# A change to a kernel

A Trainium2 kernel in raw Bass. Each change is traced through the code before it is run; then its result is given, and at the end why.

## The inputs

From the reference program:

~~~python
kernel_name = 'mk_conv_preact_d1_conv_nhwc256_65b4f3'
_drawn_inputs = setup_inputs
def setup_inputs(seed: int = 0):
    np.random.seed(seed)
    _w = jnp.asarray
    def _rec_inputs():
        import jax
        import jax.numpy as jnp
        _gk = jax.random.key(seed)
        x = -0.000125 + 0.9999 * jax.random.normal(jax.random.fold_in(_gk, 1), (2, 256, 256, 256), jnp.float32)
        return x
    x = _rec_inputs()
    def _L0_conv_setup():
        import jax, jax.numpy as jnp
        import numpy as np
        import math
        K = 3
        PAD = 1
        S = 2
        HEADS = 8
        def _unfold(z, k, pad, s):
            B, C, H, W = z.shape
            zp = jnp.pad(z, ((0, 0), (0, 0), (pad, pad), (pad, pad)))
            oh = (H + 2 * pad - k) // s + 1
            ow = (W + 2 * pad - k) // s + 1
            ri = jnp.arange(oh)[:, None] * s + jnp.arange(k)[None, :]
            rj = jnp.arange(ow)[:, None] * s + jnp.arange(k)[None, :]
            p = zp[:, :, ri, :]
            p = p[:, :, :, :, rj]
            cols = jnp.transpose(p, (0, 1, 3, 5, 2, 4)).reshape(B, C * k * k, oh * ow)
            return cols
        def _fold(cols, out_size, k, pad, s):
            B, Ckk, L = cols.shape
            C = Ckk // (k * k)
            Ho, Wo = out_size
            oh = (Ho + 2 * pad - k) // s + 1
            ow = (Wo + 2 * pad - k) // s + 1
            patches = cols.reshape(B, C, k, k, oh, ow)
            zp = jnp.zeros((B, C, Ho + 2 * pad, Wo + 2 * pad), cols.dtype)
            for ki in range(k):
                for kj in range(k):
                    zp = zp.at[:, :, ki:ki + oh * s:s, kj:kj + ow * s:s].add(patches[:, :, ki, kj])
            return zp[:, :, pad:pad + Ho, pad:pad + Wo]
        key = jax.random.key(seed)
        k1, k2, k3, k4 = jax.random.split(key, 4)
        B, H, W, C = (2, 256, 256, 256)
        kk = K * K
        x = jax.random.normal(k1, (B, H, W, C), dtype=jnp.float32)
        attn_w = jax.random.normal(k2, (K ** 4 * HEADS, C), dtype=jnp.float32) * 0.02
        attn_b = jnp.zeros((K ** 4 * HEADS,), dtype=jnp.float32)
        fan_out = kk * C
        conv_w = jax.random.normal(k3, (kk * C, C), dtype=jnp.float32) * math.sqrt(2.0 / fan_out)
        proj_w = jax.random.normal(k4, (C, C), dtype=jnp.float32) * 0.02
        proj_b = jnp.zeros((C,), dtype=jnp.float32)
        return {'x': x, 'attn_w': attn_w, 'attn_b': attn_b, 'conv_w': conv_w, 'proj_w': proj_w, 'proj_b': proj_b}
    _L0_conv_all = _L0_conv_setup()
    _L0_conv_in = {k: v for k, v in _L0_conv_all.items() if k in ('attn_w', 'attn_b', 'conv_w', 'proj_w', 'proj_b', )}
    del _L0_conv_all
    return {
        "x": x,
        "L0_conv_attn_w": _L0_conv_in["attn_w"],
        "L0_conv_attn_b": _L0_conv_in["attn_b"],
        "L0_conv_conv_w": _L0_conv_in["conv_w"],
        "L0_conv_proj_w": _L0_conv_in["proj_w"],
        "L0_conv_proj_b": _L0_conv_in["proj_b"],
    }
def setup_inputs(seed=0):
    import zlib
    import numpy as np
    out = dict(_drawn_inputs(seed))
    spreads = {'L0_conv_attn_b': (0.0, 2.0), 'L0_conv_proj_b': (0.0, 0.1)}
    factors = {'L0_conv_attn_w': 28.246}
    for name, (base, spread) in spreads.items():
        noise = np.random.default_rng([zlib.crc32(name.encode()), seed]).standard_normal(out[name].shape)
        drawn = base * np.exp(spread * noise) if base else spread * noise
        out[name] = jnp.asarray(drawn.astype(out[name].dtype))
    for name, factor in factors.items():
        out[name] = (out[name] * factor).astype(out[name].dtype)
    return out
~~~

## The kernel

This version passes the check below.

~~~python
from contextlib import ExitStack
import concourse.bass as bass
from concourse import mybir
from concourse.alu_op_type import AluOpType as ALU
F32 = mybir.dt.float32
F32R = mybir.dt.float32r
ACT = mybir.ActivationFunctionType
AX = mybir.AxisListType
B, H, W, C = 2, 256, 256, 256
P = 128
HEADS, HD, Q = 8, 32, 9
GROUPS, GC = 32, 8
J = 128
NT = B * J
AHEAD = 6
BODY = 60
PF = 3 * HEADS
NF = 3 * PF
NA = Q * NF
NG, GT, GR = 10, 13, 26
KP = Q * (GT + 1)
YR = NG * GR
BANKS = ((0, 3), (3, 6), (6, 8), (8, 10))
EV = (2, 3, 5, 7, 9)
VD = 16 * NG
AD = 16 * (GT + 1)
SM = 6
SCR = 128 * 664
ODD = P + 1
KJ_AT = (1, 2, 0)
W_DMAS = 4
ZEROED = 7
EPS = 1e-5
SCALE = HD ** -0.5
STAT_W = 32
STAT_TILES = 2 * W // STAT_W
STAT_STEPS = 9
STAT_DONE = STAT_STEPS * B
class At:
    def __init__(self, i, c):
        self.i, self.c = i, c
    def __add__(self, n):
        return At(self.i, self.c + n)
def lin(t, k, m=0):
    return k * t + m if isinstance(t, int) else (BODY * k) * t.i + (k * t.c + m)
def pairs(t, k, m=0):
    return k * (t // 2) + m if isinstance(t, int) else (BODY // 2 * k) * t.i + (k * (t.c // 2) + m)
def ring(t, n):
    return (t if isinstance(t, int) else t.c) % n
def image(t):
    return (t if isinstance(t, int) else t.c) // J
def present(t):
    return (not isinstance(t, int)) or 0 <= t < NT
def is_first(t):
    return isinstance(t, int) and t % J == 0
def is_last(t):
    return isinstance(t, int) and t % J == J - 1
def run(eng, step):
    for t in range(-AHEAD, 2):
        step(t)
    with eng.Fori(0, 120 // BODY) as i:
        for c in range(BODY):
            step(At(i, 2 + c))
    for t in range(122, 130):
        step(t)
    with eng.Fori(0, 120 // BODY) as i:
        for c in range(BODY):
            step(At(i, 130 + c))
    for t in range(250, NT + 1):
        step(t)
def build(nc, x, conv_wt, attn_wt, attn_b, proj_wt, proj_b, avg_m, ident_m, out):
    with ExitStack() as ctx:
        def sb(name, shape, dtype=F32):
            return ctx.enter_context(nc.sbuf_tensor(name, shape, dtype))
        def ps(name, shape):
            return ctx.enter_context(nc.psum_tensor(name, shape, F32))
        def sem(name):
            return ctx.enter_context(nc.semaphore(name))
        wvh = sb("wvh", [P, 2, 3, 3, C], F32R)
        wvl = sb("wvl", [P, 2, 3, 3, C], F32R)
        wah = sb("wah", [P, 2, NA], F32R)
        wal = sb("wal", [P, 2, NA], F32R)
        wph = sb("wph", [P, 2, C], F32R)
        wpl = sb("wpl", [P, 2, C], F32R)
        ab = sb("ab", [P, NA])
        pb = sb("pb", [P, C])
        ident = sb("ident", [P, P])
        gmean = sb("gmean", [P, B, GROUPS])
        vscale = sb("vscale", [P, B, 3])
        vzero = sb("vzero", [P, 1])
        cstat = sb("cstat", [P, B, 2, 2])
        pscale = sb("pscale", [P, B, 2])
        pbias = sb("pbias", [P, B, 2])
        xraw = sb("xraw", [P, 2, 2, 2, C])
        xh = sb("xh", [P, 2, 4, 2 * P + 2], F32R)
        xl = sb("xl", [P, 2, 4, 2 * P + 2], F32R)
        vtok = sb("vtok", [P, 3, Q, C])
        agvg = sb("agvg", [P, 2 * NG * (C + GR * PF)])
        tl = sb("tl", [P, NA])
        one = sb("one", [P, 2, NF])
        slab = sb("slab", [P, 2, 2 * C])
        res = sb("res", [P, 2, 2, 2 * C])
        ph = sb("ph", [P, 2, P], F32R)
        pl = sb("pl", [P, 2, P], F32R)
        sums = sb("sums", [P, 2, C])
        y3 = sb("y3", [P, 2, 3, YR])
        yh = sb("yh", [P, 2, 2, 2 * P], F32R)
        yl = sb("yl", [P, 2, 2, 2 * P], F32R)
        vg = agvg[:, 0:2 * NG * C].rearrange("p (k g c) -> p k g c", k=2, g=NG)
        ag = agvg[:, 2 * NG * C:].rearrange("p (k g r f) -> p k g r f", k=2, g=NG, r=GR)
        xt = [agvg[:, k * STAT_W * C:(k + 1) * STAT_W * C].rearrange("p (w c) -> p w c", c=C) for k in range(2)]
        wvt = vtok[:].rearrange("p k q c -> p (k q c)")[:, 0:2 * Q * C].rearrange(
            "p (a i j c) -> p a i j c", a=2, i=3, j=3)
        avgm = one[:].rearrange("p q f -> p (q f)")[:, 0:P]
        wpt = vtok[:, 2, 5:7].rearrange("p q c -> p (q c)").rearrange("p (a c) -> p a c", a=2)
        wat = y3[:].rearrange("p a j r -> p (a j r)")[:, 0:2 * NA].rearrange("p (a f) -> p a f", a=2)
        slabf = slab[:].rearrange("p e f -> p (e f)")
        sumsf = sums[:].rearrange("p k c -> p (k c)")
        resf = res[:].rearrange("p k h f -> p (k h f)")
        nb = STAT_TILES * 6
        bn = [f.rearrange("p (t k) -> p t k", k=6) for f in
              (resf[:, n * nb:(n + 1) * nb] if n < 21 else slabf[:, (n - 21) * nb:(n - 20) * nb] if n < 31 else
               sumsf[:, 0:nb] for n in range(GROUPS))]
        mv = sumsf[:, nb:nb + 2 * GROUPS].rearrange("p (g k) -> p g k", k=2)
        dev, vpart, gstd, mpart = (sumsf[:, nb + n * GROUPS:nb + (n + 1) * GROUPS] for n in range(2, 6))
        NS = B * (C + 1)
        vtf = vtok[:, 2].rearrange("p q c -> p (q c)")
        mean_c, rstd_c = (vtf[:, n * NS:(n + 1) * NS].rearrange("p (b c) -> p b c", b=B) for n in range(2))
        psv = ps("psv", [P, 2, 512])
        psc = ps("psc", [P, 2, 2, C])
        psl = ps("psl", [P, 2, 512])
        psp = ps("psp", [P, 2, C])
        psx = ps("psx", [P, 512])
        scr = nc.dram_tensor("scr_probs", (3, SCR), F32, kind="Internal").ap()
        sstat = nc.dram_tensor("scr_stat", (B, 2, C + 1), F32, kind="Internal").ap()
        s_w = sem("s_weights")
        s_w2 = sem("s_conv_weights")
        s_wh = sem("s_conv_weights_hi")
        s_wl = sem("s_conv_weights_lo")
        s_w4 = sem("s_proj_weights")
        s_wph = sem("s_proj_weights_hi")
        s_wpl = sem("s_proj_weights_lo")
        s_w3 = sem("s_logit_weights")
        s_wah = sem("s_logit_weights_hi")
        s_wal = sem("s_logit_weights_lo")
        s_zero = sem("s_zeroed")
        s_scr = sem("s_scratch_zeroed")
        s_xt = [sem("s_xt0"), sem("s_xt1")]
        s_bn = sem("s_bn")
        s_bnag = sem("s_bn_aggregated")
        s_st = sem("s_stat_vector")
        s_stp = sem("s_stat_pe")
        s_sta = sem("s_stat_act")
        s_std = sem("s_stat_stored")
        s_stl = sem("s_stat_loaded")
        s_ps = sem("s_pooled_scales_set")
        s_xl = [sem("s_x_loaded0"), sem("s_x_loaded1")]
        s_xm = sem("s_x_less_mean")
        s_xh = sem("s_x_hi")
        s_lo = sem("s_x_lo")
        s_vmm = sem("s_v_products")
        s_vev = sem("s_v_evacuated")
        s_vg = [sem("s_vg0"), sem("s_vg1")]
        s_sl = sem("s_slab_loaded")
        s_pa = sem("s_slab_summed")
        s_um = sem("s_slab_transposed")
        s_pu = sem("s_pooled_evacuated")
        s_ph = sem("s_pooled_hi")
        s_pl = sem("s_pooled_lo")
        s_l = sem("s_logits")
        s_sm = sem("s_softmax_steps")
        s_exp = sem("s_exp")
        s_as = sem("s_probs_stored")
        s_ag = [sem("s_ag0"), sem("s_ag1")]
        s_c = sem("s_combined")
        s_ye = sem("s_y_evacuated")
        s_yh = sem("s_y_hi")
        s_yl = sem("s_y_lo")
        s_pj = sem("s_projected")
        s_rl = [sem("s_res_loaded0"), sem("s_res_loaded1")]
        s_rb = sem("s_res_biased")
        s_ra = sem("s_res_added")
        s_rs = [sem("s_res_stored0"), sem("s_res_stored1")]
        def wait(eng, s, v):
            if isinstance(v, int) and v <= 0:
                return
            eng.wait_ge(s, v)
        x_rows = x.rearrange("b h w c -> (b h) w c")
        def columns(a, t):
            b = image(t)
            return a[b].rearrange("(h m) w c -> m h (w c)", m=P)[:, :, bass.ds(lin(t, 2 * C, -2 * C * J * b - C), 2 * C)]
        def column(a, b, w):
            return a[b].rearrange("(h m) w c -> m h (w c)", m=P)[:, :, w * C:(w + 1) * C]
        def res_dmas(t):
            return pairs(t, 16, 16 + (16 * image(t) if ring(t, 2) == 0 else 0))
        def move_v(eng, t, first, last):
            k, r = ring(t, 2), ring(t, 3)
            wait(eng, s_vev, lin(t, EV[-1], EV[-1]))
            for g in range(first, last):
                lo, hi = max(0, GT * g - 1), min(P, GT * g + GT)
                at = Q * (lo - (GT * g - 1))
                src = vtok[lo:hi, r].rearrange("p q c -> p (q c)")
                eng.dma_start(vg[at:at + Q * (hi - lo), k, g], src).then_inc(s_vg[k], 16)
        def y_columns(t):
            k = ring(t, 2)
            return y3[:, :, 0:2 + k:1 + k, 1:1 + 2 * P]
        block = ctx.enter_context(nc.Block())
        @block.sync
        def _(sp):
            sp.dma_start(avgm, avg_m).then_inc(s_w, 16)
            sp.dma_start(wvt, conv_wt.rearrange("(a p) i j o -> p a i j o", p=P)).then_inc(s_w2, 16)
            def stat_tiles(i):
                for k in range(2):
                    if not (isinstance(i, int) and i == 0):
                        sp.wait_ge(s_bn, 2 * i - 1 + k)
                    n = i % (W // STAT_W)
                    src = x.rearrange("b (a h) w c -> (b a) h (w c)", a=2)[
                        bass.ds((i // (W // STAT_W)) * 2 + k, 1), :, bass.ds(n * STAT_W * C, STAT_W * C)]
                    sp.dma_start(xt[k], src.rearrange("o h f -> (o h) f").rearrange(
                        "h (w c) -> h w c", c=C)).then_inc(s_xt[k], 16)
            stat_tiles(0)
            sp.dma_start(wat, attn_wt.rearrange("(a p) f -> p a f", p=P)).then_inc(s_w3, 16)
            sp.dma_start(wpt, proj_wt.rearrange("(a p) o -> p a o", p=P)).then_inc(s_w4, 16)
            sp.dma_start(ab[:], attn_b.partition_broadcast(P)).then_inc(s_w, 16)
            sp.dma_start(pb[:], proj_b.partition_broadcast(P)).then_inc(s_w, 16)
            sp.dma_start(ident[:], ident_m).then_inc(s_w, 16)
            with sp.Fori(1, B * STAT_TILES // 2) as i:
                stat_tiles(i)
            sp.wait_ge(s_st, STAT_DONE)
            sp.dma_start(sstat[:, 0:1], mean_c[0:1]).then_inc(s_std, 16)
            sp.dma_start(sstat[:, 1:2], rstd_c[0:1]).then_inc(s_std, 16)
            def load_x(t):
                k = ring(t, 2)
                wait(sp, s_lo, lin(t, 1, -1))
                for a in range(2):
                    src = x_rows[bass.ds(lin(t, 2), 2), a * P:(a + 1) * P, :].rearrange("h w c -> w h c")
                    sp.dma_start(xraw[:, k, a], src).then_inc(s_xl[k], 16)
            def store_probs(t):
                k = ring(t, 2)
                wait(sp, s_sm, lin(t, SM, SM))
                dst = bass.AP(scr.tensor, ring(t, 3) * SCR + NA, [[NA, P], [1, NA]])
                sp.dma_start(dst, tl[:]).then_inc(s_as, 16)
            def load_probs(t):
                k = ring(t, 2)
                if isinstance(t, int):
                    wait(sp, s_c, 4 * (t - 1))
                wait(sp, s_as, lin(t, 16, 16))
                for n in range(GT + 1):
                    lo, hi = max(0, 2 * n - 2), min(GR, 2 * n + 1)
                    at = ring(t, 3) * SCR + n * NA + (lo - (2 * n - 2)) * PF
                    src = bass.AP(scr.tensor, at, [[NF, Q], [GT * NA, NG], [1, (hi - lo) * PF]])
                    dst = ag[Q * n:Q * (n + 1), k, :, lo:hi].rearrange("p g r f -> p g (r f)")
                    sp.dma_start(dst, src).then_inc(s_ag[k], 16)
            load_x(0)
            load_x(1)
            sp.wait_ge(s_std, 32)
            with nc.allow_non_contiguous_dma(reason="a few statistics"):
                for b in range(B):
                    for k in range(2):
                        sp.dma_start(cstat[:, b, k, :],
                                     sstat[b, k, 1:C + 1].rearrange("(a c) -> c a", a=2)).then_inc(s_stl, 16)
                    src = bass.AP(sstat.tensor, (2 * b + 1) * (C + 1), [[2, P], [1, 3]])
                    sp.dma_start(vscale[:, b], src).then_inc(s_stl, 16)
            sp.wait_ge(s_zero, ZEROED)
            for k in range(3):
                sp.dma_start(scr[k].rearrange("(p f) -> p f", p=P),
                             agvg[:, 2 * NG * C:2 * NG * C + SCR // P]).then_inc(s_scr, 16)
            sp.wait_ge(s_scr, 48)
            def step(t):
                if present(t + 2):
                    store_probs(t + 2)
                if present(t + 1):
                    move_v(sp, t + 1, 0, NG // 2)
                if present(t + 5) and not (isinstance(t, int) and t + 5 < 2):
                    load_x(t + 5)
                if present(t + 2):
                    load_probs(t + 2)
            run(sp, step)
        @block.gpsimd
        def _(pool):
            nc.gpsimd.memset(vtf[:, 0:2 * NS], 0.0).then_inc(s_zero, 1)
            nc.gpsimd.memset(vzero[:], 0.0).then_inc(s_zero, 1)
            nc.gpsimd.memset(xh[:, :, :, P:P + 1].bitcast(F32), 0.0).then_inc(s_zero, 1)
            nc.gpsimd.memset(xl[:, :, :, P:P + 1].bitcast(F32), 0.0).then_inc(s_zero, 1)
            pool.wait_ge(s_wph, 1)
            nc.gpsimd.tensor_tensor(wpl[:], wpt, wph[:].bitcast(F32), ALU.subtract).then_inc(s_wpl, 1)
            pool.wait_ge(s_wpl, 1)
            pool.wait_ge(s_wah, 1)
            nc.gpsimd.tensor_tensor(wal[:], wat, wah[:].bitcast(F32), ALU.subtract).then_inc(s_wal, 1)
            pool.wait_ge(s_wal, 1)
            nc.gpsimd.memset(y3[:], 0.0).then_inc(s_zero, 1)
            pool.wait_ge(s_wh, 1)
            pool.wait_ge(s_wl, 1)
            nc.gpsimd.memset(vtok[:, 0, 0:Q:3], 0.0).then_inc(s_zero, 1)
            pool.wait_ge(s_st, STAT_DONE)
            pool.wait_ge(s_w, W_DMAS * 16)
            def less_mean(t):
                k = ring(t, 2)
                wait(pool, s_xl[k], pairs(t, 32, 32))
                cols = xraw[:, k].rearrange("p a r (g c) -> p (a r) g c", c=GC)
                mean = gmean[:, image(t)].unsqueeze(1).unsqueeze(3).broadcast_to([P, 4, GROUPS, GC])
                nc.gpsimd.tensor_tensor(cols, cols, mean, ALU.subtract).then_inc(s_xm, 1)
            def load_slab(t):
                b = image(t)
                wait(pool, s_pa, lin(t, 2))
                src = x[b].rearrange("(i e) w c -> i e (w c)", e=2)[:, :, bass.ds(lin(t, 2 * C, -2 * C * J * b), 2 * C)]
                pool.dma_start(slab[:], src).then_inc(s_sl, 16)
            def sum_slab(t):
                k = ring(t, 2)
                wait(pool, s_sl, lin(t, 16, 16))
                nc.gpsimd.tensor_tensor(slab[:, 0], slab[:, 0], slab[:, 1], ALU.add).then_inc(s_pa, 1)
                wait(pool, s_pl, lin(t, 1, -1))
                wait(pool, s_pa, lin(t, 2, 1))
                nc.gpsimd.tensor_tensor(sums[:, k], slab[:, 0, 0:C], slab[:, 0, C:2 * C], ALU.add).then_inc(s_pa, 1)
            def load_res(t):
                k = ring(t, 2)
                if not (isinstance(t, int) and t < 2):
                    wait(pool, s_rs[k], res_dmas(t + -2))
                if is_first(t):
                    b = image(t)
                    if b > 0:
                        pool.dma_start(res[:, k, :, 0:C], column(x, b - 1, W - 1)).then_inc(s_rl[k], 16)
                    pool.dma_start(res[:, k, :, C:2 * C], column(x, b, 0)).then_inc(s_rl[k], 16)
                else:
                    pool.dma_start(res[:, k], columns(x, t)).then_inc(s_rl[k], 16)
            def bias_res(t):
                k = ring(t, 2)
                n = 1 if isinstance(t, int) and t == 0 else 2
                wait(pool, s_rl[k], res_dmas(t))
                tile = res[:, k, :, (2 - n) * C:].rearrange("p h (w c) -> p h w c", c=C)
                nc.gpsimd.tensor_tensor(tile, tile, pb[:].unsqueeze(1).unsqueeze(1).broadcast_to([P, 2, n, C]),
                                        ALU.add).then_inc(s_rb, 1)
            def store_res(t):
                k = ring(t, 2)
                if is_first(t):
                    b = image(t)
                    if b > 0:
                        pool.dma_start(column(out, b - 1, W - 1), res[:, k, :, 0:C]).then_inc(s_rs[k], 16)
                    pool.dma_start(column(out, b, 0), res[:, k, :, C:2 * C]).then_inc(s_rs[k], 16)
                else:
                    pool.dma_start(columns(out, t), res[:, k]).then_inc(s_rs[k], 16)
            def step(t):
                if present(t):
                    load_res(t)
                if present(t + 4):
                    less_mean(t + 4)
                if present(t + 5):
                    sum_slab(t + 5)
                if present(t + 6):
                    load_slab(t + 6)
                if present(t + -1):
                    wait(pool, s_ra, lin(t, 2))
                if present(t):
                    bias_res(t)
                if present(t + -1):
                    store_res(t + -1)
            run(pool, step)
            pool.wait_ge(s_rs[0], res_dmas(NT - 2))
            pool.dma_start(res[:, 0, :, 0:C], column(x, B - 1, W - 1)).then_inc(s_rl[0], 16)
            pool.wait_ge(s_rl[0], res_dmas(NT - 2) + 16)
            nc.gpsimd.tensor_tensor(res[:, 0, :, 0:C], res[:, 0, :, 0:C],
                                    pb[:].unsqueeze(1).broadcast_to([P, 2, C]), ALU.add).then_inc(s_rb, 1)
            pool.wait_ge(s_ra, 2 * NT + 1)
            pool.dma_start(column(out, B - 1, W - 1), res[:, 0, :, 0:C]).then_inc(s_rs[0], 16)
            pool.wait_ge(s_rs[1], res_dmas(NT - 1))
            pool.wait_ge(s_rs[0], res_dmas(NT - 2) + 16)
        @block.tensor
        def _(pe):
            pe.wait_ge(s_w, W_DMAS * 16)
            for b in range(B):
                pe.wait_ge(s_st, STAT_STEPS * b + 1)
                nc.tensor.matmul(psx[:, 0:GROUPS], avgm, mpart, start=True, stop=True).then_inc(s_stp, 1)
                pe.wait_ge(s_st, STAT_STEPS * b + 5)
                nc.tensor.matmul(psx[:, 0:GROUPS], avgm, vpart, start=True, stop=True).then_inc(s_stp, 1)
            def product(t, bank, at, row, ki, n):
                k = ring(t, 2)
                first = (ODD - 1, 0, ODD)[ki]
                kj = slice(0, 2) if n == 2 else slice(2, 3)
                terms = [(x_part, w_part, a) for a in range(2)
                         for x_part, w_part in ((xl, wvh), (xh, wvl), (xh, wvh))]
                for m, (x_part, w_part, a) in enumerate(terms):
                    last = nc.tensor.matmul(psv[:, bank, at * C:(at + n) * C],
                                            x_part[:, k, 2 * a + row, first:first + P],
                                            w_part[:, a, ki, kj].rearrange("p j c -> p (j c)"),
                                            start=(m == 0), stop=(m == len(terms) - 1))
                return last
            def v_group(t, i):
                bank = (ring(t, 2) + i) % 2
                if i == 0:
                    wait(pe, s_lo, lin(t, 1, 1))
                wait(pe, s_vev, lin(t, 9, EV[i - 2]) if i >= 2 else lin(t, 9, EV[3 + i] - 9))
                if i == 0:
                    product(t, bank, 0, 0, 0, 1)
                    last = product(t, bank, 1, 0, 1, 1)
                elif i == 1:
                    last = product(t, bank, 0, 0, 2, 1)
                else:
                    last = product(t, bank, 0, 1, i - 2, 2)
                last.then_inc(s_vmm, 1)
            def logits(t):
                wait(pe, s_pl, lin(t, 1, 1))
                wait(pe, s_sm, lin(t, SM, 1 - SM))
                for n in range(2):
                    terms = [(p_part, w_part, a) for a in range(2)
                             for p_part, w_part in ((pl, wah), (ph, wal), (ph, wah))]
                    for m, (p_part, w_part, a) in enumerate(terms):
                        last = nc.tensor.matmul(psl[:, n, 0:NA // 2], p_part[:, a],
                                                w_part[:, a, n * (NA // 2):(n + 1) * (NA // 2)],
                                                start=(m == 0), stop=(m == len(terms) - 1))
                last.then_inc(s_l, 1)
            def combine(t, s):
                k = ring(t, 2)
                if s == 0:
                    wait(pe, s_vg[k], pairs(t, VD, VD))
                    wait(pe, s_ag[k], pairs(t, AD, AD))
                wait(pe, s_ye, lin(t, 4, s - 1))
                g0, g1 = BANKS[s]
                for g in range(g0, g1):
                    probs = ag[0:KP, k, g].rearrange("p r (n j) -> p n r j", n=HEADS)
                    for n in range(HEADS):
                        part = slice(HD * (n % 4), HD * (n % 4) + HD)
                        last = nc.tensor.matmul(psc[part, s % 2, n // 4, 3 * GR * (g - g0):3 * GR * (g - g0 + 1)],
                                                vg[0:KP, k, g, n * HD:(n + 1) * HD], probs[:, n],
                                                start=True, stop=True, skip_group_check=True)
                last.then_inc(s_c, 1)
            def column_products(n, h, into):
                terms = [(y_part, w_part, a) for a in range(2)
                         for y_part, w_part in ((yl, wph), (yh, wpl), (yh, wph))]
                for m, (y_part, w_part, a) in enumerate(terms):
                    last = nc.tensor.matmul(psp[:, into], y_part[:, a, 1 - n, h * P:(h + 1) * P], w_part[:, a],
                                            start=(m == 0), stop=(m == len(terms) - 1))
                return last
            def project(t, h):
                wait(pe, s_yl, lin(t, 1, 1))
                wait(pe, s_ra, lin(t, 2, h))
                for n in range(2):
                    last = column_products(n, h, n)
                last.then_inc(s_pj, 1)
            def transpose_slab(t):
                k = ring(t, 2)
                wait(pe, s_pa, lin(t, 2, 2))
                wait(pe, s_pu, lin(t, 1))
                for a in range(2):
                    last = nc.tensor.transpose(psx[:, a * P:(a + 1) * P], sums[:, k, a * P:(a + 1) * P], ident[:])
                last.then_inc(s_um, 1)
            pe.wait_ge(s_st, STAT_DONE)
            pe.wait_ge(s_wl, 1)
            pe.wait_ge(s_zero, ZEROED)
            def step(t):
                here, ahead, behind = present(t), present(t + 2), present(t + -1)
                if here:
                    combine(t, 0)
                    combine(t, 1)
                    combine(t, 2)
                    combine(t, 3)
                if behind:
                    project(t + -1, 1)
                if present(t + 4):
                    transpose_slab(t + 4)
                if present(t + 3):
                    logits(t + 3)
                if ahead:
                    v_group(t + 2, 0)
                    v_group(t + 2, 1)
                    v_group(t + 2, 2)
                if here:
                    project(t, 0)
                if ahead:
                    v_group(t + 2, 3)
                    v_group(t + 2, 4)
            run(pe, step)
            pe.wait_ge(s_yl, NT + 1)
            pe.wait_ge(s_ra, 2 * NT)
            for h in range(2):
                last = column_products(0, h, h)
            last.then_inc(s_pj, 1)
        def halves(a, k):
            lead = a[:, k]
            return bass.AP(lead.tensor, lead.offset, [list(lead.ap[0]), list(lead.ap[1]), [ODD, 2], [1, P]])
        def by_parity(k):
            return xraw[:, k].rearrange("p a r (l e) -> p (a r) e l", e=2)
        @block.scalar
        def _(act):
            act.wait_ge(s_w2, 16)
            nc.scalar.activation(wvh[:], wvt, ACT.Copy).then_inc(s_wh, 1)
            act.wait_ge(s_w4, 16)
            nc.scalar.activation(wph[:], wpt, ACT.Copy).then_inc(s_wph, 1)
            act.wait_ge(s_w3, 16)
            nc.scalar.activation(wah[:], wat, ACT.Copy).then_inc(s_wah, 1)
            for b in range(B):
                act.wait_ge(s_st, STAT_STEPS * b + 6)
                nc.scalar.activation(gstd, gstd, ACT.Sqrt).then_inc(s_sta, 1)
            def x_hi(t):
                k = ring(t, 2)
                wait(act, s_xm, lin(t, 1, 1))
                wait(act, s_vmm, lin(t, 5, -5))
                nc.scalar.activation(halves(xh, k), by_parity(k), ACT.Copy).then_inc(s_xh, 1)
            def v_out(t, i):
                k, bank = ring(t, 3), (ring(t, 2) + i) % 2
                b = image(t)
                wait(act, s_vmm, lin(t, 5, i + 1))
                if i == 2:
                    wait(act, s_vg[ring(t, 2)], pairs(t, VD))
                if i < 2:
                    for n in range(2 - i):
                        ki = 2 * i + n
                        nc.scalar.activation(vtok[:, k, 3 * ki + 1], psv[:, bank, n * C:(n + 1) * C], ACT.Copy,
                                             scale=vscale[:, b, ki:ki + 1]).then_inc(s_vev, 1)
                else:
                    ki = i - 2
                    nc.scalar.activation(vtok[:, k, 3 * ki + 2], psv[:, bank, 0:C], ACT.Copy,
                                         scale=vscale[:, b, ki:ki + 1]).then_inc(s_vev, 1)
                    nc.scalar.activation(vtok[:, (k + 1) % 3, 3 * ki], psv[:, bank, C:2 * C], ACT.Copy,
                                         scale=vzero[:] if is_last(t) else vscale[:, b, ki:ki + 1]).then_inc(s_vev, 1)
            def exp(t):
                k = ring(t, 2)
                wait(act, s_sm, lin(t, SM, 3))
                nc.scalar.activation(tl[:], tl[:], ACT.Exp, scale=SCALE).then_inc(s_exp, 1)
            def pool_out(t):
                k, b = ring(t, 2), image(t)
                wait(act, s_um, lin(t, 1, 1))
                wait(act, s_l, lin(t, 1))
                for a in range(2):
                    last = nc.scalar.activation(sums[:, k, a * P:(a + 1) * P], psx[:, a * P:(a + 1) * P], ACT.Identity,
                                                scale=pscale[:, b, a:a + 1], bias=pbias[:, b, a:a + 1])
                last.then_inc(s_pu, 1)
                wait(act, s_pu, lin(t, 1, 1))
                nc.scalar.activation(ph[:], sums[:, k].rearrange("p (a i) -> p a i", a=2), ACT.Copy).then_inc(s_ph, 1)
            def y_hi(t):
                wait(act, s_pj, lin(t, 2))
                wait(act, s_ye, lin(t, 4, 4))
                nc.scalar.activation(yh[:], y_columns(t), ACT.Copy).then_inc(s_yh, 1)
            act.wait_ge(s_ps, 3)
            act.wait_ge(s_zero, ZEROED)
            def step(t):
                here, ahead = present(t), present(t + 2)
                if present(t + 3):
                    x_hi(t + 3)
                if present(t + 1):
                    move_v(act, t + 1, NG // 2, NG)
                if here:
                    y_hi(t)
                if present(t + 4):
                    pool_out(t + 4)
                if ahead:
                    v_out(t + 2, 0)
                    v_out(t + 2, 1)
                if present(t + 3):
                    exp(t + 3)
                if ahead:
                    v_out(t + 2, 2)
                    v_out(t + 2, 3)
                    v_out(t + 2, 4)
            run(act, step)
            act.wait_ge(s_pj, 2 * NT)
            nc.scalar.activation(yh[:, :, 1], y3[:, :, 1, 1:1 + 2 * P], ACT.Copy).then_inc(s_yh, 1)
        @block.vector
        def _(dve):
            def image_stats(b):
                with dve.Fori(b * STAT_TILES // 2, (b + 1) * STAT_TILES // 2) as i:
                    for k in range(2):
                        dve.wait_ge(s_xt[k], 16 * (i + 1))
                        tile = xt[k].rearrange("p w (g c) -> p g w c", g=GROUPS)
                        for n in range(GROUPS):
                            last = nc.vector.bn_stats(
                                bn[n][:, bass.ds(2 * (i - b * STAT_TILES // 2) + k, 1)].rearrange("p a k -> p (a k)"),
                                tile[:, n])
                        last.then_inc(s_bn, 1)
                base = STAT_STEPS * b
                dve.wait_ge(s_bn, STAT_TILES * (b + 1))
                for n in range(GROUPS):
                    last = nc.vector.bn_aggr(mv[:, n], bn[n].rearrange("p t k -> p (t k)"))
                last.then_inc(s_bnag, 1)
                dve.wait_ge(s_bnag, b + 1)
                nc.vector.tensor_copy(mpart, mv[:, :, 0]).then_inc(s_st, 1)
                dve.wait_ge(s_stp, 2 * b + 1)
                nc.vector.tensor_copy(gmean[:, b], psx[:, 0:GROUPS]).then_inc(s_st, 1)
                dve.wait_ge(s_st, base + 2)
                nc.vector.tensor_tensor(dev, mpart, gmean[:, b], ALU.subtract).then_inc(s_st, 1)
                dve.wait_ge(s_st, base + 3)
                nc.vector.tensor_tensor(dev, dev, dev, ALU.mult).then_inc(s_st, 1)
                dve.wait_ge(s_st, base + 4)
                nc.vector.tensor_tensor(vpart, dev, mv[:, :, 1], ALU.add).then_inc(s_st, 1)
                dve.wait_ge(s_stp, 2 * b + 2)
                nc.vector.tensor_scalar(gstd, psx[:, 0:GROUPS], EPS, None, ALU.add).then_inc(s_st, 1)
                dve.wait_ge(s_sta, b + 1)
                nc.vector.reciprocal(gstd, gstd).then_inc(s_st, 1)
                dve.wait_ge(s_st, base + 7)
                for dst, src in ((mean_c, gmean[:, b]), (rstd_c, gstd)):
                    nc.vector.tensor_copy(dst[:, b, 1:C + 1].rearrange("p (g c) -> p g c", c=GC),
                                          src.unsqueeze(2).broadcast_to([P, GROUPS, GC])).then_inc(s_st, 1)
                dve.wait_ge(s_st, base + STAT_STEPS)
            dve.wait_ge(s_w2, 16)
            dve.wait_ge(s_wh, 1)
            nc.vector.tensor_tensor(wvl[:], wvt, wvh[:].bitcast(F32), ALU.subtract).then_inc(s_wl, 1)
            dve.wait_ge(s_zero, 1)
            for b in range(B):
                image_stats(b)
            nc.vector.memset(agvg[:], 0.0).then_inc(s_zero, 1)
            dve.wait_ge(s_stl, 16 * 3 * B)
            nc.vector.tensor_scalar(pscale[:], cstat[:, :, 1], 0.25, None, ALU.mult).then_inc(s_ps, 1)
            nc.vector.tensor_tensor(pbias[:], cstat[:, :, 0], cstat[:, :, 1], ALU.mult).then_inc(s_ps, 1)
            dve.wait_ge(s_ps, 2)
            nc.vector.tensor_scalar(pbias[:], pbias[:], -1.0, None, ALU.mult).then_inc(s_ps, 1)
            dve.wait_ge(s_w, W_DMAS * 16)
            def over_q(a):
                return a.unsqueeze(1).broadcast_to([P, Q, NF])
            def x_lo(t):
                k = ring(t, 2)
                wait(dve, s_xh, lin(t, 1, 1))
                nc.vector.tensor_tensor(halves(xl, k), by_parity(k), halves(xh, k).bitcast(F32),
                                        ALU.subtract).then_inc(s_lo, 1)
            def pooled_lo(t):
                k = ring(t, 2)
                wait(dve, s_ph, lin(t, 1, 1))
                nc.vector.tensor_tensor(pl[:], sums[:, k].rearrange("p (a i) -> p a i", a=2), ph[:].bitcast(F32), ALU.subtract).then_inc(s_pl, 1)
            def softmax_in(t):
                k = ring(t, 2)
                lg = tl[:].rearrange("p (q f) -> p q f", q=Q)
                wait(dve, s_l, lin(t, 1, 1))
                wait(dve, s_as, lin(t, 16))
                nc.vector.tensor_tensor(tl[:].rearrange("p (a f) -> p a f", a=2), psl[:, :, 0:NA // 2],
                                        ab[:].rearrange("p (a f) -> p a f", a=2), ALU.add).then_inc(s_sm, 1)
                dve.wait_ge(s_sm, lin(t, SM, 1))
                nc.vector.tensor_reduce(one[:, 0], lg.rearrange("p q f -> p f q"), AX.X, ALU.max).then_inc(s_sm, 1)
                dve.wait_ge(s_sm, lin(t, SM, 2))
                nc.vector.tensor_tensor(lg, lg, over_q(one[:, 0]), ALU.subtract).then_inc(s_sm, 1)
            def softmax_out(t):
                k = ring(t, 2)
                e = tl[:].rearrange("p (q f) -> p q f", q=Q)
                wait(dve, s_exp, lin(t, 1, 1))
                nc.vector.tensor_reduce(one[:, 1], e.rearrange("p q f -> p f q"), AX.X, ALU.add).then_inc(s_sm, 1)
                dve.wait_ge(s_sm, lin(t, SM, 4))
                nc.vector.reciprocal(one[:, 1], one[:, 1]).then_inc(s_sm, 1)
                dve.wait_ge(s_sm, lin(t, SM, 5))
                nc.vector.tensor_tensor(e, e, over_q(one[:, 1]), ALU.mult).then_inc(s_sm, 1)
            def y_out(t, s):
                k = ring(t, 2)
                g0, g1 = BANKS[s]
                rows, n = slice(GR * g0, GR * g1), GR * (g1 - g0)
                y = psc[:, s % 2, :, 0:3 * n].rearrange("p a (r j) -> p a j r", j=3)
                wait(dve, s_c, lin(t, 4, s + 1))
                if s == 0:
                    wait(dve, s_ye, lin(t, 4))
                    wait(dve, s_yl, lin(t, 1))
                if not is_first(t):
                    nc.vector.tensor_tensor(y3[:, :, 1 + k, rows], y[:, :, 0], y3[:, :, 1 + k, rows], ALU.add)
                nc.vector.tensor_copy(y3[:, :, 0:3 - k:2 - k, rows], y[:, :, 1:3]).then_inc(s_ye, 1)
            def y_lo(t):
                wait(dve, s_yh, lin(t, 1, 1))
                nc.vector.tensor_tensor(yl[:], y_columns(t), yh[:].bitcast(F32), ALU.subtract).then_inc(s_yl, 1)
            def res_add(t, h):
                k = ring(t, 2)
                n = 1 if isinstance(t, int) and t == 0 else 2
                wait(dve, s_rb, lin(t, 1, 1))
                wait(dve, s_pj, lin(t, 2, h + 1))
                tile = res[:, k, h, (2 - n) * C:].rearrange("p (w c) -> p w c", c=C)
                nc.vector.tensor_tensor(tile, psp[:, 2 - n:], tile, ALU.add).then_inc(s_ra, 1)
            dve.wait_ge(s_zero, ZEROED)
            def step(t):
                here, behind = present(t), present(t + -1)
                if here:
                    y_out(t, 0)
                    y_out(t, 1)
                    y_out(t, 2)
                    y_out(t, 3)
                if present(t + 3):
                    x_lo(t + 3)
                if behind:
                    res_add(t + -1, 1)
                if here:
                    y_lo(t)
                if present(t + 3):
                    softmax_in(t + 3)
                if present(t + 4):
                    pooled_lo(t + 4)
                if present(t + 3):
                    softmax_out(t + 3)
                if here:
                    res_add(t, 0)
            run(dve, step)
            dve.wait_ge(s_yh, NT + 1)
            nc.vector.tensor_tensor(yl[:, :, 1], y3[:, :, 1, 1:1 + 2 * P], yh[:, :, 1].bitcast(F32),
                                    ALU.subtract).then_inc(s_yl, 1)
            dve.wait_ge(s_rb, NT + 1)
            dve.wait_ge(s_pj, 2 * NT + 1)
            nc.vector.tensor_tensor(res[:, 0, :, 0:C], psp[:], res[:, 0, :, 0:C], ALU.add).then_inc(s_ra, 1)
def kernel(**inputs):
    import numpy as np
    import concourse.bacc as bacc
    from concourse.bass_utils import run_bass_kernel_spmd
    conv_wt = np.asarray(inputs["L0_conv_conv_w"]).reshape(3, 3, C, C)[:, [2, 0, 1]].transpose(3, 0, 1, 2)
    attn_wt = np.asarray(inputs["L0_conv_attn_w"]).reshape(HEADS, 3, 3, Q, C).transpose(4, 3, 1, 0, 2).reshape(C, NA)
    attn_b = np.asarray(inputs["L0_conv_attn_b"]).reshape(HEADS, 3, 3, Q).transpose(3, 1, 0, 2).reshape(NA)
    arrays = {
        "x": np.asarray(inputs["x"]), "conv_wt": conv_wt, "attn_wt": attn_wt, "attn_b": attn_b,
        "proj_wt": np.asarray(inputs["L0_conv_proj_w"]).T, "proj_b": np.asarray(inputs["L0_conv_proj_b"]),
        "avg_m": np.full((P, P), 1.0 / P, np.float32),
        "ident_m": np.eye(P, dtype=np.float32),
    }
    arrays = {f"in_{k}": np.ascontiguousarray(v) for k, v in arrays.items()}
    nc = bacc.Bacc("TRN2", target_bir_lowering=False, num_devices=1)
    args = [nc.dram_tensor(k, v.shape, F32, kind="ExternalInput").ap() for k, v in arrays.items()]
    out = nc.dram_tensor("out_y", (B, H, W, C), F32, kind="ExternalOutput").ap()
    build(nc, *args, out)
    r = run_bass_kernel_spmd(nc, [arrays], core_ids=[0])
    return r.results[0]["out_y"]
~~~

## The check

Each version is built for the chip and then run in the instruction-level simulator with its race detector on. The run must end, and the outputs must be finite and agree with the reference within bounds. A version can fail by a data race, a semaphore race, a deadlock, NaN or inf, wrong values, a read of memory that it has not written, or a refusal by the build. The simulator fills memory that was never written with NaN and refuses most reads of bytes that still belong to an earlier tile.

## Change 1, to the kernel above

~~~diff
--- before.py
+++ after.py
@@ -85,7 +85,6 @@
         ab = sb("ab", [P, NA])
         pb = sb("pb", [P, C])
         ident = sb("ident", [P, P])
-        gmean = sb("gmean", [P, B, GROUPS])
         vscale = sb("vscale", [P, B, 3])
         vzero = sb("vzero", [P, 1])
         cstat = sb("cstat", [P, B, 2, 2])
@@ -97,7 +96,6 @@
         vtok = sb("vtok", [P, 3, Q, C])
         agvg = sb("agvg", [P, 2 * NG * (C + GR * PF)])
         tl = sb("tl", [P, NA])
-        one = sb("one", [P, 2, NF])
         slab = sb("slab", [P, 2, 2 * C])
         res = sb("res", [P, 2, 2, 2 * C])
         ph = sb("ph", [P, 2, P], F32R)
@@ -111,7 +109,7 @@
         xt = [agvg[:, k * STAT_W * C:(k + 1) * STAT_W * C].rearrange("p (w c) -> p w c", c=C) for k in range(2)]
         wvt = vtok[:].rearrange("p k q c -> p (k q c)")[:, 0:2 * Q * C].rearrange(
             "p (a i j c) -> p a i j c", a=2, i=3, j=3)
-        avgm = one[:].rearrange("p q f -> p (q f)")[:, 0:P]
+        avgm = tl[:, 0:P]
         wpt = vtok[:, 2, 5:7].rearrange("p q c -> p (q c)").rearrange("p (a c) -> p a c", a=2)
         wat = y3[:].rearrange("p a j r -> p (a j r)")[:, 0:2 * NA].rearrange("p (a f) -> p a f", a=2)
         slabf = slab[:].rearrange("p e f -> p (e f)")
@@ -131,6 +129,8 @@
         psl = ps("psl", [P, 2, 512])
         psp = ps("psp", [P, 2, C])
         psx = ps("psx", [P, 512])
+        one = psx[:, 2 * P:2 * P + 2 * NF].rearrange("p (k f) -> p k f", k=2)
+        gmean = psx[:, 2 * P + 2 * NF:2 * P + 2 * NF + B * GROUPS].rearrange("p (b g) -> p b g", b=B)
         scr = nc.dram_tensor("scr_probs", (3, SCR), F32, kind="Internal").ap()
         sstat = nc.dram_tensor("scr_stat", (B, 2, C + 1), F32, kind="Internal").ap()
         s_w = sem("s_weights")
@@ -204,6 +204,11 @@
         def y_columns(t):
             k = ring(t, 2)
             return y3[:, :, 0:2 + k:1 + k, 1:1 + 2 * P]
+        def halves(a, k):
+            lead = a[:, k]
+            return bass.AP(lead.tensor, lead.offset, [list(lead.ap[0]), list(lead.ap[1]), [ODD, 2], [1, P]])
+        def by_parity(k):
+            return xraw[:, k].rearrange("p a r (l e) -> p (a r) e l", e=2)
         block = ctx.enter_context(nc.Block())
         @block.sync
         def _(sp):
@@ -233,6 +238,8 @@
                 k = ring(t, 2)
                 wait(sp, s_lo, lin(t, 1, -1))
                 for a in range(2):
+                    if a == 1:
+                        wait(sp, s_c, lin(t, 4, -16))
                     src = x_rows[bass.ds(lin(t, 2), 2), a * P:(a + 1) * P, :].rearrange("h w c -> w h c")
                     sp.dma_start(xraw[:, k, a], src).then_inc(s_xl[k], 16)
             def store_probs(t):
@@ -294,12 +301,14 @@
             nc.gpsimd.memset(vtok[:, 0, 0:Q:3], 0.0).then_inc(s_zero, 1)
             pool.wait_ge(s_st, STAT_DONE)
             pool.wait_ge(s_w, W_DMAS * 16)
-            def less_mean(t):
-                k = ring(t, 2)
-                wait(pool, s_xl[k], pairs(t, 32, 32))
-                cols = xraw[:, k].rearrange("p a r (g c) -> p (a r) g c", c=GC)
-                mean = gmean[:, image(t)].unsqueeze(1).unsqueeze(3).broadcast_to([P, 4, GROUPS, GC])
-                nc.gpsimd.tensor_tensor(cols, cols, mean, ALU.subtract).then_inc(s_xm, 1)
+            def x_lo(t):
+                k = ring(t, 2)
+                wait(pool, s_xh, lin(t, 1, 1))
+                nc.gpsimd.tensor_tensor(halves(xl, k), by_parity(k), halves(xh, k).bitcast(F32),
+                                        ALU.subtract).then_inc(s_lo, 1)
+            def y_lo(t):
+                wait(pool, s_yh, lin(t, 1, 1))
+                nc.gpsimd.tensor_tensor(yl[:], y_columns(t), yh[:].bitcast(F32), ALU.subtract).then_inc(s_yl, 1)
             def load_slab(t):
                 b = image(t)
                 wait(pool, s_pa, lin(t, 2))
@@ -309,7 +318,7 @@
                 k = ring(t, 2)
                 wait(pool, s_sl, lin(t, 16, 16))
                 nc.gpsimd.tensor_tensor(slab[:, 0], slab[:, 0], slab[:, 1], ALU.add).then_inc(s_pa, 1)
-                wait(pool, s_pl, lin(t, 1, -1))
+                wait(pool, s_um, lin(t, 1, -1))
                 wait(pool, s_pa, lin(t, 2, 1))
                 nc.gpsimd.tensor_tensor(sums[:, k], slab[:, 0, 0:C], slab[:, 0, C:2 * C], ALU.add).then_inc(s_pa, 1)
             def load_res(t):
@@ -342,8 +351,8 @@
             def step(t):
                 if present(t):
                     load_res(t)
-                if present(t + 4):
-                    less_mean(t + 4)
+                if present(t + 3):
+                    x_lo(t + 3)
                 if present(t + 5):
                     sum_slab(t + 5)
                 if present(t + 6):
@@ -351,10 +360,15 @@
                 if present(t + -1):
                     wait(pool, s_ra, lin(t, 2))
                 if present(t):
-                    bias_res(t)
+                    y_lo(t)
                 if present(t + -1):
                     store_res(t + -1)
+                if present(t):
+                    bias_res(t)
             run(pool, step)
+            pool.wait_ge(s_yh, NT + 1)
+            nc.gpsimd.tensor_tensor(yl[:, :, 1], y3[:, :, 1, 1:1 + 2 * P], yh[:, :, 1].bitcast(F32),
+                                    ALU.subtract).then_inc(s_yl, 1)
             pool.wait_ge(s_rs[0], res_dmas(NT - 2))
             pool.dma_start(res[:, 0, :, 0:C], column(x, B - 1, W - 1)).then_inc(s_rl[0], 16)
             pool.wait_ge(s_rl[0], res_dmas(NT - 2) + 16)
@@ -439,7 +453,7 @@
             def transpose_slab(t):
                 k = ring(t, 2)
                 wait(pe, s_pa, lin(t, 2, 2))
-                wait(pe, s_pu, lin(t, 1))
+                wait(pe, s_pl, lin(t, 1))
                 for a in range(2):
                     last = nc.tensor.transpose(psx[:, a * P:(a + 1) * P], sums[:, k, a * P:(a + 1) * P], ident[:])
                 last.then_inc(s_um, 1)
@@ -474,11 +488,6 @@
             for h in range(2):
                 last = column_products(0, h, h)
             last.then_inc(s_pj, 1)
-        def halves(a, k):
-            lead = a[:, k]
-            return bass.AP(lead.tensor, lead.offset, [list(lead.ap[0]), list(lead.ap[1]), [ODD, 2], [1, P]])
-        def by_parity(k):
-            return xraw[:, k].rearrange("p a r (l e) -> p (a r) e l", e=2)
         @block.scalar
         def _(act):
             act.wait_ge(s_w2, 16)
@@ -517,15 +526,15 @@
                 wait(act, s_sm, lin(t, SM, 3))
                 nc.scalar.activation(tl[:], tl[:], ACT.Exp, scale=SCALE).then_inc(s_exp, 1)
             def pool_out(t):
-                k, b = ring(t, 2), image(t)
+                b = image(t)
                 wait(act, s_um, lin(t, 1, 1))
                 wait(act, s_l, lin(t, 1))
                 for a in range(2):
-                    last = nc.scalar.activation(sums[:, k, a * P:(a + 1) * P], psx[:, a * P:(a + 1) * P], ACT.Identity,
+                    last = nc.scalar.activation(psx[:, a * P:(a + 1) * P], psx[:, a * P:(a + 1) * P], ACT.Identity,
                                                 scale=pscale[:, b, a:a + 1], bias=pbias[:, b, a:a + 1])
                 last.then_inc(s_pu, 1)
                 wait(act, s_pu, lin(t, 1, 1))
-                nc.scalar.activation(ph[:], sums[:, k].rearrange("p (a i) -> p a i", a=2), ACT.Copy).then_inc(s_ph, 1)
+                nc.scalar.activation(ph[:], psx[:, 0:2 * P].rearrange("p (a i) -> p a i", a=2), ACT.Copy).then_inc(s_ph, 1)
             def y_hi(t):
                 wait(act, s_pj, lin(t, 2))
                 wait(act, s_ye, lin(t, 4, 4))
@@ -605,15 +614,15 @@
             dve.wait_ge(s_w, W_DMAS * 16)
             def over_q(a):
                 return a.unsqueeze(1).broadcast_to([P, Q, NF])
-            def x_lo(t):
-                k = ring(t, 2)
-                wait(dve, s_xh, lin(t, 1, 1))
-                nc.vector.tensor_tensor(halves(xl, k), by_parity(k), halves(xh, k).bitcast(F32),
-                                        ALU.subtract).then_inc(s_lo, 1)
+            def less_mean(t):
+                k = ring(t, 2)
+                wait(dve, s_xl[k], pairs(t, 32, 32))
+                cols = xraw[:, k].rearrange("p a r (g c) -> p (a r) g c", c=GC)
+                mean = gmean[:, image(t)].unsqueeze(1).unsqueeze(3).broadcast_to([P, 4, GROUPS, GC])
+                nc.vector.tensor_tensor(cols, cols, mean, ALU.subtract).then_inc(s_xm, 1)
             def pooled_lo(t):
-                k = ring(t, 2)
                 wait(dve, s_ph, lin(t, 1, 1))
-                nc.vector.tensor_tensor(pl[:], sums[:, k].rearrange("p (a i) -> p a i", a=2), ph[:].bitcast(F32), ALU.subtract).then_inc(s_pl, 1)
+                nc.vector.tensor_tensor(pl[:], psx[:, 0:2 * P].rearrange("p (a i) -> p a i", a=2), ph[:].bitcast(F32), ALU.subtract).then_inc(s_pl, 1)
             def softmax_in(t):
                 k = ring(t, 2)
                 lg = tl[:].rearrange("p (q f) -> p q f", q=Q)
@@ -646,9 +655,6 @@
                 if not is_first(t):
                     nc.vector.tensor_tensor(y3[:, :, 1 + k, rows], y[:, :, 0], y3[:, :, 1 + k, rows], ALU.add)
                 nc.vector.tensor_copy(y3[:, :, 0:3 - k:2 - k, rows], y[:, :, 1:3]).then_inc(s_ye, 1)
-            def y_lo(t):
-                wait(dve, s_yh, lin(t, 1, 1))
-                nc.vector.tensor_tensor(yl[:], y_columns(t), yh[:].bitcast(F32), ALU.subtract).then_inc(s_yl, 1)
             def res_add(t, h):
                 k = ring(t, 2)
                 n = 1 if isinstance(t, int) and t == 0 else 2
@@ -664,12 +670,10 @@
                     y_out(t, 1)
                     y_out(t, 2)
                     y_out(t, 3)
-                if present(t + 3):
-                    x_lo(t + 3)
+                if present(t + 4):
+                    less_mean(t + 4)
                 if behind:
                     res_add(t + -1, 1)
-                if here:
-                    y_lo(t)
                 if present(t + 3):
                     softmax_in(t + 3)
                 if present(t + 4):
@@ -679,9 +683,6 @@
                 if here:
                     res_add(t, 0)
             run(dve, step)
-            dve.wait_ge(s_yh, NT + 1)
-            nc.vector.tensor_tensor(yl[:, :, 1], y3[:, :, 1, 1:1 + 2 * P], yh[:, :, 1].bitcast(F32),
-                                    ALU.subtract).then_inc(s_yl, 1)
             dve.wait_ge(s_rb, NT + 1)
             dve.wait_ge(s_pj, 2 * NT + 1)
             nc.vector.tensor_tensor(res[:, 0, :, 0:C], psp[:], res[:, 0, :, 0:C], ALU.add).then_inc(s_ra, 1)
~~~

### Trace

1. The diff, hunk by hunk.
- `gmean` and `one` leave SBUF. Their new home is `psx`: `one` at columns 256..399, `gmean` at 400..463.
- `avgm` becomes `tl[:, 0:P]`.
- `halves` and `by_parity` move earlier in the source.
- `load_x` gains a wait on `s_c` before its second DMA.
- On Pool, `less_mean` goes out and `x_lo` and `y_lo` come in. `sum_slab` waits on `s_um` instead of `s_pl`. `bias_res` follows `store_res`. A final `yl` subtract is added.
- On PE, `transpose_slab` waits on `s_pl` instead of `s_pu`.
- On ACT, `pool_out` works in place in `psx[:, 0:256]`.
- On DVE, `less_mean` comes in, `x_lo` and `y_lo` go out, and `pooled_lo` reads `psx`.

2. Space and operand rules. 464 columns is below 512, so `psx` stays one 2 KiB bank. SBUF use shrinks. Pool's new operands (`xl`, `xraw`, `xh`, `yl`, `y3`, `yh`) are all SBUF, and `less_mean`, which now reads PSUM, has left Pool. Each DVE instruction has at most one PSUM tensor input: `dev` takes `mpart` and `gmean`; softmax takes `lg` and `one`; `pooled_lo` takes `psx` and `ph`. All PSUM writes by ACT and DVE are fp32. These are legal.

3. Does `avgm` in `tl` die early? The first write of `tl` by compute is `softmax_in(0)`, after `wait(dve, s_l, 1)`. PE reaches `logits(0)` only after both statistics matmuls. The bytes are safe.

4. Do the `start=True` matmuls into `psx` erase `gmean`? The Trainium skill's PSUM page says a first matmul clears status bits over the bank, not data. The statistics matmuls write columns 0..31 and the transposes 0..255. `gmean[:, b]` keeps its values. In the statistics phase the engines alternate through `s_st` and `s_stp`: for b=0, matmul 1 waits for 1, the `gmean` copy for `s_stp` 1, matmul 2 for `s_st` 5. Nothing overlaps there.

5. What did the removed DVE `x_lo` order? SP waited on `s_lo`, which implied that `y_out(t, 3)` had finished, hence `s_c >= 4t+4`. In the loop `load_probs(t+2)` has no `s_c` wait of its own and overwrites the slot that `combine(t)` reads. The new wait for `load_x(t+5)` is 4(t+5)-16 = 4t+4, issued just before `load_probs(t+2)`. At t=0 it is 4; at t=50 it is 204. At t=252, `load_x` is absent and the integer branch waits 4(254-1)=1012 = 4t+4. `move_v(t+1)` needs 4t, met a step earlier. Ordering is restored.

6. Buffers of the moved subtracts. Pool `x_lo(t+3)` waits for `s_xh` t+4, and `x_hi` waited for `s_vmm` 5(t+2), so `v_group(t+1)` no longer reads that `xl` slot. Pool `y_lo(t)` stands after `wait(pool, s_ra, lin(t, 2))`; 2t means `res_add(t-1, 1)` and therefore `project(t-1, 1)` are done, so `yl` is free. `y_out(t+1, 0)` still waits for `s_yl` t+1 before changing `y3`. The final subtract waits for `s_yh` 257, after `act.wait_ge(s_pj, 2 * NT)`. No hole in these.

7. `sums` and `pl`. PE alone reads `sums` now. `sum_slab(2)` waits for `s_um` 1, the transpose of 0 from the same slot. `pooled_lo(t+4)` still follows `softmax_in(t+3)`, which waited for `s_l` t+4, so `logits(t+3)` is done with `pl`.

8. Can the engines block in a cycle? In step t, DVE `less_mean(t+4)` needs SP's loads from step t-1, which need `x_lo(t+2)` (Pool, step t-1) and `combine(t-1, 3)`. Pool's `sum_slab(t+5)` needs `transpose_slab(t+4)`, which needs `s_pa` and `s_pl` from step t-1 and, before it, `project(t-1, 1)`, fed by `y_lo(t-1)` and `res_add(t-1, 0)`. Pool's `y_lo(t)` needs `y_hi(t)`, which needs `s_pj` 2t and `s_ye` 4t+4. `res_add(t, 0)` needs `bias_res(t)`, now after `store_res(t-1)`, still in Pool's step t. At the start, t=-4 runs `less_mean(0)` on the preloaded x, and `x_lo(0)` comes at t=-3. Every chain goes backwards.

9. Who is in the `psx` bank together? The PSUM page says that two engines in one bank and quadrant at once collide, even at different columns and even reader against reader. Take PE against DVE `softmax_out` first. `transpose_slab(t+4)` waits for `s_pl` t+4, but `softmax_out(t+2)` follows that `pooled_lo(t+3)` on DVE. PE has however passed `project(t-1, 1)`, which waits for `s_ra` 2t-1 from `res_add(t-1, 0)`, later on DVE's FIFO. That pair is ordered.

10. PE against DVE `less_mean(t+4)`. After `combine(t, 3)` PE runs `project(t-1, 1)` and then `transpose_slab(t+4)`, writing `psx`. DVE, after `y_out(t, 3)` has waited for `s_c` 4t+4, runs `less_mean(t+4)`, reading `gmean` in `psx`. The transpose's waits are `s_pa` 2t+10 and `s_pl` t+4, both from step t-1. DVE's wait is `s_xl`, whose load waited only for `s_c` 4t and `s_lo`. Neither side waits for the other. At t=10 the transpose of 14 and `less_mean(14)` are unordered in one bank, on all 128 partitions.

11. ACT against DVE. `pool_out(t+4)` waits for `s_um` t+5 and `s_l` t+4, then reads and writes `psx[:, 0:256]` and reads it again into `ph`. `softmax_in(t+3)` waits for `s_l` t+4 as well; after its first add it writes `one[:, 0]` and then reads it, with waits on `s_sm` only. Both are released by the same `logits(t+3)`. DVE waits for `s_ph` only later, in `pooled_lo(t+4)`. ACT's accesses and DVE's reduce and subtract are unordered in the same bank. Columns differ, but by the page's rule that does not help. In the earlier version `one` and `gmean` were in SBUF and the transpose and its evacuation alternated through `s_pu`.

12. Weighing. Values, ring slots and the replaced waits hold, and no hang appears. What remains is the shared `psx` bank: transpose against `less_mean`, and `pool_out` against `softmax_in`, recurring almost every step with windows released by the same events. The remaining doubt is whether byte-disjoint accesses in one bank are reported. The forecast is a PSUM bank conflict, reported as a race.

Verdict before the run: it fails with a data race (chance of passing: 30 in 100).

### Result

The version failed with a data race.

~~~text
PsumBankConflict: PSUM bank conflict (core 0): DVE READ(psx) and the earlier PE WRITE(psx) both use PSUM bank 7, partitions 0-31, and nothing orders them: the earlier instruction is PE instruction #6 and engine DVE is only synchronized with PE instructions through #4.
Prior Instruction I-10709 :  PE Matmult out=[dt.float32@psx_set+128:[[512, 128], [1, 128]]] in=[dt.float32@ident_set:[[128, 128], [1, 128]], dt.float32@sums_set+128:[[512, 128], [1, 128]]] start_tensor_calc=True stop_tensor_calc=True is_transpose=True tile_size=(128, 128) tile_position=(0, 0)  update:S[s_slab_transposed]++1
Current Instruction I-46029 : DVE TensorTensor wait:S[s_x_loaded0]>=32 out=[dt.float32@xraw_set:[[2048, 128], [1, 1024]]] in=[dt.float32@xraw_set:[[2048, 128], [1, 1024]], dt.float32@psx_set+400:[[512, 128], [0, 4], [1, 32], [0, 8]]] op=AluOpType.subtract  update:S[s_x_less_mean]++1
~~~

## Trying a fix

Step 10 found this pair; here t is -4: PE #6 is the second transpose of slab 0 (`psx` column 128), the DVE read is `less_mean(0)` (`gmean`, column 400), bank 7. Step 11's `pool_out` against `softmax_in` needs ordering too; both waits can follow DVE's queue.

~~~diff
--- before.py
+++ after.py
@@ -455,4 +455,5 @@
                 wait(pe, s_pa, lin(t, 2, 2))
                 wait(pe, s_pl, lin(t, 1))
+                wait(pe, s_xm, lin(t, 1, 1))
                 for a in range(2):
                     last = nc.tensor.transpose(psx[:, a * P:(a + 1) * P], sums[:, k, a * P:(a + 1) * P], ident[:])
@@ -675,8 +676,8 @@
                 if behind:
                     res_add(t + -1, 1)
+                if present(t + 4):
+                    pooled_lo(t + 4)
                 if present(t + 3):
                     softmax_in(t + 3)
-                if present(t + 4):
-                    pooled_lo(t + 4)
                 if present(t + 3):
                     softmax_out(t + 3)
~~~

The transpose now follows `less_mean` of its own index and, through DVE's queue, the softmax before it. `pooled_lo(t+4)` waits for ACT's last read, so `softmax_in(t+3)` comes after `pool_out(t+4)`. `pl` stays safe because `pool_out` waited for `logits(t+3)`. The new waits reach back only to earlier steps or earlier instructions, and both counts end at 256. A race hidden behind the first one is the remaining risk. Chance of passing: 85 in 100.

The patched version passed the check.

The run confirms that the patched version passes; it was not run on a chip. It shows neither edit necessary alone: step 11's pair, which the swap orders, was never reported. The patch cures the fault and gives up overlaps, among them transpose with `less_mean`, and `pool_out` with `softmax_in`. "The new waits" is wrong: one wait is new, on `less_mean(t+4)` in the same step. It makes the transpose's `s_pl` wait redundant.

## Why change 1 failed

The deciding rule is in the PSUM skill page: two engines conflict by bank and quadrant, whichever columns they use. Before the change `less_mean` ran on Pool and read `gmean` from SBUF, so it never touched the transpose's bank.

A chip would be harmed when the accesses overlap: the page measured the collision error even at disjoint columns, and mostly wrong data for colliding reads. This kernel was not run on a chip.

The trace in hindsight. The forecast was right. Step 10 decided it, naming this very pair; its t=10 is a later instance, and the first is t=-4.

Step 8 is false in "Pool's `sum_slab(t+5)` needs `transpose_slab(t+4)`": the wait is `s_um` t+4, which `transpose_slab(t+3)` fulfils.

Step 9 is false in "That pair is ordered" for t=-2 and -1. There `project(t-1, 1)` and `combine(t, s)` are absent, and `transpose_slab(t+4)` waits on DVE only for `pooled_lo(t+3)`, which precedes `softmax_out(t+2)`. At t=0 `project(t-1, 1)` is absent too, but `combine(0, 2)` waits for `s_ye` 1 from `y_out(0, 0)`, which follows `softmax_out(2)` on DVE, so the pair is ordered. From t=1 the claim holds as step 9 argues it. In the patched version the wait on `s_xm` closes the gap at t=-2 and -1 as well, because `less_mean(t+4)` follows `softmax_out(t+2)` on DVE.

The result settles the doubt of step 12: byte-disjoint accesses in one bank are reported. The list in step 12 misses a pair: `pool_out(t+4)` and `less_mean(t+4)` use the bank unordered too, because neither wait of `pool_out` reaches that `less_mean`. In the patched version `pool_out(t+4)` waits for the transpose, which now follows `less_mean(t+4)`. The patched version also orders step 11's pair, with `one` still in `psx`.

To carry over. When small tensors move from SBUF into spare columns of a PSUM bank, list every engine that touches that bank and check that waits order each pair of accesses by different engines per bank and quadrant, prologue steps included, even where the columns are disjoint.
